# A change to a kernel

A Trainium2 kernel in raw Bass. Each change is traced through the code before it is run; then its result is given, and at the end why.

## The inputs

From the reference program:

~~~python
kernel_name = 'mk_gnn_ffn_d1_gnn_r8_42f988'
_drawn_inputs = setup_inputs
def setup_inputs(seed: int=0):
    np.random.seed(seed)
    _w = jnp.asarray
    def _rec_inputs():
        import jax
        import jax.numpy as jnp
        _gk = jax.random.key(seed)
        x = -0.0006008 + 1.001 * jax.random.normal(jax.random.fold_in(_gk, 1), (6250, 256), jnp.float32)
        src = jax.random.randint(jax.random.fold_in(_gk, 2), (100000,), 0, 6250, jnp.int32)
        dst = jax.random.randint(jax.random.fold_in(_gk, 3), (100000,), 0, 6250, jnp.int32)
        _o = jnp.argsort(dst, stable=True)
        src = src[_o]
        dst = dst[_o]
        return (x, src, dst)
    x, src, dst = _rec_inputs()
    def _L0_gnn_setup():
        import jax, jax.numpy as jnp
        import numpy as np
        N_NODES = 1250
        key = jax.random.key(seed)
        k1, k2, k3, k4 = jax.random.split(key, 4)
        h = jax.random.normal(k1, (N_NODES, 256), dtype=jnp.float32)
        edge_index = jax.random.randint(k2, (2, 40000), 0, N_NODES, dtype=jnp.int64)
        W = jax.random.normal(k3, (256, 512), dtype=jnp.float32) * (1.0 / np.sqrt(512.0))
        b = jax.random.normal(k4, (256,), dtype=jnp.float32) * 0.01
        return {'h': h, 'edge_index': edge_index, 'W': W, 'b': b}
    _L0_gnn_all = _L0_gnn_setup()
    _L0_gnn_in = {k: v for k, v in _L0_gnn_all.items() if k in ('W', 'b')}
    del _L0_gnn_all
    def _L0_ffn_setup():
        import jax, jax.numpy as jnp
        import numpy as np
        E = 8
        K = 2
        D = 256
        H = 512
        DOUT = 256
        EPS = 1e-05
        key = jax.random.key(seed)
        ks = jax.random.split(key, 9)
        s = 0.02
        return {'x': jax.random.normal(ks[0], (4, 1024, D), jnp.float32), 'gamma': 1.0 + 0.05 * jax.random.normal(ks[1], (D,), jnp.float32), 'beta': 0.05 * jax.random.normal(ks[2], (D,), jnp.float32), 'Wr': 0.01 * jax.random.normal(ks[3], (D, E), jnp.float32), 'br': jnp.zeros((E,), jnp.float32), 'W1': s * jax.random.normal(ks[4], (E, D, H), jnp.float32), 'b1': s * jax.random.normal(ks[5], (E, H), jnp.float32), 'W2': s * jax.random.normal(ks[6], (E, H, DOUT), jnp.float32), 'b2': s * jax.random.normal(ks[7], (E, DOUT), jnp.float32)}
    _L0_ffn_all = _L0_ffn_setup()
    _L0_ffn_in = {k: v for k, v in _L0_ffn_all.items() if k in ('gamma', 'beta', 'Wr', 'br', 'W1', 'b1', 'W2', 'b2')}
    del _L0_ffn_all
    return {'x': x, 'src': src, 'dst': dst, 'L0_gnn_W': _L0_gnn_in['W'], 'L0_gnn_b': _L0_gnn_in['b'], 'L0_ffn_gamma': _L0_ffn_in['gamma'], 'L0_ffn_beta': _L0_ffn_in['beta'], 'L0_ffn_Wr': _L0_ffn_in['Wr'], 'L0_ffn_br': _L0_ffn_in['br'], 'L0_ffn_W1': _L0_ffn_in['W1'], 'L0_ffn_b1': _L0_ffn_in['b1'], 'L0_ffn_W2': _L0_ffn_in['W2'], 'L0_ffn_b2': _L0_ffn_in['b2']}
def setup_inputs(seed=0):
    import zlib
    import numpy as np
    out = dict(_drawn_inputs(seed))
    spreads = {'L0_ffn_br': (0.0, 0.1)}
    factors = {'L0_gnn_b': 7.441,
     'L0_ffn_gamma': 7.443,
     'L0_ffn_beta': 6.444,
     'L0_ffn_b1': 8.0,
     'L0_ffn_b2': 5.237}
    for name, (base, spread) in spreads.items():
        noise = np.random.default_rng([zlib.crc32(name.encode()), seed]).standard_normal(out[name].shape)
        drawn = base * np.exp(spread * noise) if base else spread * noise
        out[name] = jnp.asarray(drawn.astype(out[name].dtype))
    for name, factor in factors.items():
        out[name] = (out[name] * factor).astype(out[name].dtype)
    return out
~~~

## The kernel

This version passes the check below. Parts that the changes do not touch are left out, as marked.

~~~python
from contextlib import ExitStack
import concourse.bass as bass
from concourse import mybir
F32 = mybir.dt.float32
BF16 = mybir.dt.bfloat16
I32 = mybir.dt.int32
U32 = mybir.dt.uint32
ALU = mybir.AluOpType
ACT = mybir.ActivationFunctionType
AX_X = mybir.AxisListType.X
ds = bass.ds
P = 128
CREDIT = 16
EPS = 1e-5
class Event:
    def __init__(self, nc, name, per=1, credit_by=None):
        self.sem = nc.alloc_semaphore(name)
        self.per, self.done, self.credit = per, 0, 0
        if credit_by is not None:
            self.credit = per
            credit_by.sem_inc(self.sem, per)
    def inc(self, instruction):
        instruction.then_inc(self.sem, 1)
        self.done += 1
        return self.done
    def wait(self, engine, n=None, round=0, back=0, apart=False):
        n = self.per if n is None else n
        value = round * self.per + (n + self.credit - back * self.per)
        if apart and not isinstance(round, int):
            value = engine.to_reg(value)
            engine.wait_ge(self.sem, 1)
        engine.wait_ge(self.sem, value)
class Chain(Event):
    def begin(self, round=0):
        self.done, self.round = 0, round
    def then(self, engine, instruction, apart=False):
        n = self.inc(instruction)
        self.wait(engine, n, self.round, apart=apart)
        return n
    def end(self):
        assert self.done == self.per, (self.done, self.per)
def build(nc, x, src, dst, gnn_w, gnn_b, gamma, beta, wr, br, w1, b1, w2, b2, out):
    pe, dve, act, pool, sp = nc.tensor, nc.vector, nc.scalar, nc.gpsimd, nc.sync
    N, D = x.shape
    (E,) = src.shape
    X, _, H = w1.shape
    DO = w2.shape[2]
    DC = D // P
    HC = H // P
    NT = -(-N // P)
    ET = -(-E // P)
    TAIL = N - (NT - 1) * P
    B = 7
    NB = NT // B
    assert NT == B * NB and NB % 2 == 1 and D == 256 and DO == D and H == 512 and X == 8
    SPR = 17
    STEPS = SPR * NT
    assert STEPS >= ET + NT - 1
    HALF = 9
    SB = STEPS // B
    assert SB * B == STEPS and SB <= P
    TABLE = STEPS - NT + 1
    FIRSTS = ET - 1
    ROW = D + 4
    QUEUE = (NT + 1) * P
    IDLE = X * QUEUE
    TRASH = IDLE + P
    QROWS = TRASH + 2 * P
    QUEUE_TILES = (2 * N + X * (P - 1)) // P
    PAIRS = -(-QUEUE_TILES // 2)
    QT = 2 * PAIRS + 4
    OUT_ROWS = out.shape[0]
    assert OUT_ROWS >= N + P and OUT_ROWS >= NT * P
    def sb(name, shape, dt=F32):
        return nc.alloc_sbuf_tensor(name, shape, dt)
    g_rows = nc.dram_tensor("g_rows", (NT * P, D), F32).ap()
    src_tab = nc.dram_tensor("src_tab", (TABLE * P,), I32).ap()
    dst_tab = nc.dram_tensor("dst_tab", (TABLE * P,), I32).ap()
    b1_new = nc.dram_tensor("b1_new", (X, H), F32).ap()
    queue = nc.dram_tensor("queue", (QROWS, ROW), F32).ap()
    w1_sb = sb("w1_sb", [P, X, DC, H])
    region = sb("region", [P, X * HC * DO])
    xall = sb("xall", [P, NT, D])
    GW = D + 1
    acc = sb("acc", [P, NT * GW])
    acc3 = acc[:, :].rearrange("p (t c) -> p t c", t=NT)
    pay = sb("pay", [P, 2, B, ROW])
    pairbuf = sb("pairbuf", [P, 4, D])
    rowsb, trsb = pairbuf[:, 0:2, :], pairbuf[:, 2:4, :]
    wgt = sb("wgt", [P, 2 * DC, D])
    ident = sb("ident", [P, P])
    ones = sb("ones", [P, P])
    tri_b = sb("tri_b", [P, P], BF16)
    ones_b = sb("ones_b", [P, P], BF16)
    iota = sb("iota", [P, P])
    pcol = sb("pcol", [P, 1])
    pcol_i = sb("pcol_i", [P, 1], I32)
    gb_row = sb("gb_row", [1, D])
    n_row = sb("n_row", [1, STEPS], I32)
    mv = sb("mv", [P, B, 2])
    rstd = sb("rstd", [P, NT])
    nmr = sb("nmr", [P, NT])
    b1_col = sb("b1_col", [P, X * HC])
    b1_sb = sb("b1_sb", [X * HC, P])
    stats = sb("stats", [P, B, 6])
    sd = sb("sd", [P, B])
    idx_a = sb("idx_a", [P, HALF], I32)
    idx_b = sb("idx_b", [P, SPR - HALF], I32)
    wr_sb = sb("wr_sb", [P, DC, X])
    br_row = sb("br_row", [1, X])
    gam = sb("gam", [P, DC])
    bet = sb("bet", [P, DC])
    def at(base, offset, *shape):
        n = 1
        for s in shape:
            n *= s
        v = base[:, offset:offset + n]
        if len(shape) == 2:
            v = v.rearrange("p (a b) -> p a b", a=shape[0])
        return v, offset + n
    pay_flat = pay[:, :, :, :].rearrange("p a b c -> p (a b c)")
    fst_i, o = at(region, 0, FIRSTS)
# ... lines 123 to 128 left out
    RELW = STEPS + SPR
    assert o <= X * HC * DO - RELW
    rel, _ = at(region, X * HC * DO - RELW, RELW)
    grow, o = at(region, 0, SPR, GW)
    hot_a, o = at(region, o, HALF, P)
    hot_b, o = at(region, o, SPR - HALF, P)
    assert o <= X * HC * DO - RELW
    w2_sb = region[:, :].rearrange("p (e k o) -> p e k o", e=X, k=HC)
    iota_i, o = at(pay_flat, 0, STEPS)
    iota_f, o = at(pay_flat, o, STEPS)
# ... lines 139 to 142 left out
    pad_i = pairbuf[:, 0:4, :].rearrange("p a b -> p (a b)")[0:1, 0:8 * P].rearrange("p (a b) -> p a b", a=2).bitcast(I32)
    w1_flat = w1_sb[:, :, :, :].rearrange("p e c h -> p (e c h)")
    stage = [at(w1_flat, k * B * D, B, D)[0] for k in range(2)]
    LATE = -(-2 * B * D // (DC * H))
    psum = [nc.alloc_psum_tensor(f"psum{n}", [P, 512], F32) for n in range(8)]
    def sem(name):
        return nc.alloc_semaphore(name)
    c_dve = Chain(nc, "c_dve")
    c_dve.begin()
    c_dve.per = 0
    c_pool = Chain(nc, "c_pool")
    c_pool.begin()
    c_pool.per = 0
    c_pe = Chain(nc, "c_pe")
    c_pe.begin()
    c_pe.per = 0
    c_act = Chain(nc, "c_act")
    c_act.begin()
    c_act.per = 0
    s_edges, s_fst, s_small, s_gw, s_w1 = (sem(n) for n in ("s_edges", "s_fst", "s_small", "s_gw", "s_w1"))
    act.dma_start(src_tab[0:E], src[:]).then_inc(s_edges, 16)
    act.dma_start(dst_tab[0:E], dst[:]).then_inc(s_edges, 16)
    act.dma_start(fst_i[0:1, :], dst[P:E:P].unsqueeze(0), allow_slow_non_contiguous=True).then_inc(s_fst, 16)
    act.dma_start(wg_sb[:, :, :], gnn_w.rearrange("(o p) i -> p o i", p=P)).then_inc(s_gw, 16)
    act.dma_start(gb_row[:, :], gnn_b.unsqueeze(0)).then_inc(s_small, 16)
    act.dma_start(gam[:, :], gamma.rearrange("(c p) -> p c", p=P), allow_slow_non_contiguous=True).then_inc(s_small, 16)
    act.dma_start(bet[:, :], beta.rearrange("(c p) -> p c", p=P), allow_slow_non_contiguous=True).then_inc(s_small, 16)
    act.dma_start(wr_sb[:, :, :], wr.rearrange("(c p) e -> p c e", p=P)).then_inc(s_small, 16)
    act.dma_start(br_row[:, :], br.unsqueeze(0)).then_inc(s_small, 16)
    act.dma_start(b1_sb[:, :], b1.rearrange("e (k p) -> (e k) p", p=P)).then_inc(s_small, 16)
    pool.iota(iota_i, [[1, STEPS]], channel_multiplier=0)
    t_iota = c_pool.inc(pool.iota(pcol_i[:, :], [[0, 1]], channel_multiplier=1))
    step_i = sb("step_i", [P, B], I32)
    t_step = c_pool.inc(pool.iota(step_i[:, :], [[SB, B]], channel_multiplier=1))
    t_zeros = c_pool.inc(pool.memset(acc[:, :], 0.0))
    PADN = TABLE * P - E
    dve.memset(pad_i[:, 0, :], 0)
    t_pad = c_dve.inc(dve.memset(pad_i[:, 1, :], 2 * NT * P))
    c_dve.wait(sp, t_pad)
    sp.dma_start(src_tab[E:E + PADN].unsqueeze(0), pad_i[:, 0, 0:PADN]).then_inc(s_edges, 16)
    sp.dma_start(dst_tab[E:E + PADN].unsqueeze(0), pad_i[:, 1, 0:PADN]).then_inc(s_edges, 16)
    t_tail = c_dve.inc(dve.memset(xall[96:P, NT - 1, :], 0.0))
    dve.memset(ones[:, :], 1.0)
    dve.memset(ones_b[:, :], 1.0)
# ... lines 187 to 189 left out
    c_dve.then(dve, dve.tensor_copy(pcol[:, :], pcol_i[:, :]))
    dve.tensor_scalar(ident[:, :], iota[:, :], pcol[:, 0:1], None, ALU.is_equal)
    bound = sb("bound", [P, 1])
    dve.tensor_scalar(bound[:, :], pcol[:, :], float(P), float(P), ALU.mult, ALU.add)
    t_const = c_dve.inc(dve.tensor_scalar(tri_b[:, :], iota[:, :], pcol[:, 0:1], None, ALU.is_gt))
    s_x, s_tail = [sem("s_x0"), sem("s_x1")], sem("s_tail")
    for b in range(NB):
        if b == 1:
            c_dve.wait(sp, t_tail)
            sp.dma_start(xall[0:TAIL, NT - 1, :], x[(NT - 1) * P:N, :]).then_inc(s_tail, 16)
        if b >= 2:
            sp.wait_ge(s_x[b % 2], 16 * (b // 2))
        t0, t1 = b * B, min((b + 1) * B, NT - 1)
        sp.dma_start(xall[:, t0:t1, :], x[t0 * P:t1 * P, :].rearrange("(t p) d -> p t d", p=P)).then_inc(s_x[b % 2], 16)
    for e in range(LATE, X):
        sp.dma_start(w1_sb[:, e, :, :], w1[e].rearrange("(c p) h -> p c h", p=P)).then_inc(s_w1, 16)
    c_dve.wait(pe, t_const)
    pe.wait_ge(s_gw, 16)
    for c in range(2 * DC):
        for o_ in range(2):
            i = pe.transpose(psum[4 + c // 2][:, (c % 2) * D + o_ * P:(c % 2) * D + (o_ + 1) * P],
                             wg_sb[:, o_, c * P:(c + 1) * P], ident[:, :])
    t = c_pe.inc(i)
    c_pe.wait(dve, t)
    for g in range(DC):
        i = dve.tensor_copy(wgt[:, 2 * g:2 * g + 2, :].rearrange("p a b -> p (a b)"), psum[4 + g][:, :])
    t_wgt = c_dve.inc(i)
    dve.wait_ge(s_fst, 16)
    t_fst = c_dve.inc(dve.tensor_copy(fst_f[0:1, :], fst_i[0:1, :]))
    c_dve.wait(pe, t_fst)
    pe.matmul(psum[0][0:NT, 0:512], ones[0:1, 0:NT], fst_f[0:1, 0:512], start=True, stop=True)
    t = c_pe.inc(pe.matmul(psum[1][0:NT, 0:FIRSTS - 512], ones[0:1, 0:NT], fst_f[0:1, 512:FIRSTS], start=True, stop=True))
    c_pe.wait(dve, t)
    c_dve.wait(dve, t_const)
    dve.tensor_scalar(below[0:NT, 0:512], psum[0][0:NT, 0:512], bound[0:NT, 0:1], None, ALU.is_lt)
    c_dve.then(dve, dve.tensor_scalar(below[0:NT, 512:FIRSTS], psum[1][0:NT, 0:FIRSTS - 512], bound[0:NT, 0:1], None, ALU.is_lt))
    key = sb("key", [P, 1])
    c_dve.then(dve, dve.tensor_reduce(key[0:NT, :], below[0:NT, :], AX_X, ALU.add))
    c_dve.then(dve, dve.tensor_tensor(key[0:NT, :], key[0:NT, :], pcol[0:NT, :], ALU.add))
    t = c_dve.inc(dve.tensor_scalar(passed[0:NT, :], iota_f[0:NT, :], key[0:NT, 0:1], None, ALU.is_gt))
    c_dve.wait(pe, t)
    pe.matmul(psum[0][0:1, 0:512], ones[0:NT, 0:1], passed[0:NT, 0:512], start=True, stop=True)
    pe.matmul(psum[1][0:1, 0:STEPS - 512], ones[0:NT, 0:1], passed[0:NT, 512:STEPS], start=True, stop=True)
    for b in range(B):
        m = pe.matmul(psum[2][0:SB, b:b + 1], passed[0:NT, b * SB:(b + 1) * SB], ones[0:NT, 0:1], start=True, stop=True)
    t = c_pe.inc(m)
    c_pe.wait(dve, t)
    last = float(NT - 1)
    dve.tensor_scalar(n_row[0:1, 0:512], psum[0][0:1, 0:512], last, None, ALU.min)
    t_nrow = c_dve.inc(dve.tensor_scalar(n_row[0:1, 512:STEPS], psum[1][0:1, 0:STEPS - 512], last, None, ALU.min))
    n_col, step_col, e_col, e_idx = sb("n_col", [P, B]), sb("step_col", [P, B]), sb("e_col", [P, B]), sb("e_idx", [P, B], I32)
    c_pool.wait(dve, t_step)
    dve.tensor_copy(step_col[:, :], step_i[:, :])
    c_dve.then(dve, dve.tensor_scalar(n_col[0:SB, :], psum[2][0:SB, 0:B], last, None, ALU.min))
    c_dve.then(dve, dve.tensor_tensor(e_col[0:SB, :], step_col[0:SB, :], n_col[0:SB, :], ALU.subtract))
    t = c_dve.inc(dve.tensor_copy(e_idx[0:SB, :], e_col[0:SB, :]))
    t_ncol = c_dve.inc(dve.tensor_scalar(n_col[0:SB, :], n_col[0:SB, :], float(P), None, ALU.mult))
    c_dve.wait(pool, t)
    pool.wait_ge(s_edges, 64)
    s_tab = sem("s_tab")
    for k, tab in enumerate((src_tab, dst_tab)):
        tiles = tab.rearrange("(a b) -> a b", b=P)
        for b in range(B):
            pool.indirect_dma_start(tab_i[0:SB, k * B + b, :], None, tiles,
                                    bass.IndirectOffsetOnAxis(e_idx[0:SB, b:b + 1], 0)).then_inc(s_tab, 16)
    pool.wait_ge(s_tab, 16 * 2 * B)
    c_dve.wait(pool, t_ncol)
    c_pool.then(pool, pool.tensor_copy(tab_f[0:SB, :, :], tab_i[0:SB, :, :]))
    t_tabf = c_pool.inc(pool.tensor_tensor(tab_f[0:SB, B:2 * B, :], tab_f[0:SB, B:2 * B, :],
                                           n_col[0:SB, :].unsqueeze(2).broadcast_to([SB, B, P]), ALU.subtract))
    s_g = [sem("s_g0"), sem("s_g1")]
    ln = Chain(nc, "ln_dve", per=5)
    ln_sd = Event(nc, "ln_sd")
    n_h = Event(nc, "n_h", B)
    n_tr = Event(nc, "n_tr", B)
    n_cp = Event(nc, "n_cp", B)
    n_mm = Event(nc, "n_mm", B)
    n_g = Event(nc, "n_g", B)
    for k in range(2):
        act.sem_inc(s_g[k], CREDIT)
    def tile_stats(b, j):
        return dve.bn_stats(stats[:, j, :], xall[:, ds(b * B + j, 1), :].rearrange("p a d -> p (a d)"))
    def scales(b, stats_done):
        ln.begin(b)
        ln.then(dve, stats_done, apart=True)
        for j in range(B):
            i = dve.bn_aggr(mv[:, j, :], stats[:, j, :])
        ln.then(dve, i)
        t = ln.inc(dve.tensor_scalar(sd[:, :], mv[:, :, 1], EPS, None, ALU.add))
        ln.wait(act, t, b)
        ln_sd.inc(act.activation(sd[:, :], sd[:, :], ACT.Sqrt))
        ln_sd.wait(dve, 1, b)
        r = rstd[:, ds(b * B, B)]
        ln.then(dve, dve.reciprocal(r, sd[:, :]))
        ln.inc(dve.scalar_tensor_tensor(nmr[:, ds(b * B, B)], mv[:, :, 0], -1.0, r, ALU.mult, ALU.mult))
        ln.end()
    def norm(b, par, landed, staged):
        ln.wait(act, None, b)
        for j in range(B + 2):
            if j < B:
                if j >= 2:
                    n_tr.wait(act, j - 1, b)
                n_h.inc(act.activation(rowsb[:, j % 2, :], xall[:, ds(b * B + j, 1), :].rearrange("p a d -> p (a d)"), ACT.Identity,
                                       bias=nmr[:, ds(b * B + j, 1)], scale=rstd[:, ds(b * B + j, 1)]))
                n_h.wait(pe, j + 1, b)
                if j >= 2:
                    n_cp.wait(pe, j - 1, b)
                for c in range(DC):
                    i = pe.transpose(psum[j % 2][:, c * P:(c + 1) * P], rowsb[:, j % 2, c * P:(c + 1) * P], ident[:, :])
                n_tr.inc(i)
                n_tr.wait(dve, j + 1, b)
                if j >= 2:
                    n_mm.wait(dve, j - 1, b)
                n_cp.inc(dve.tensor_copy(trsb[:, j % 2, :], psum[j % 2][:, 0:D]))
            if landed is not None:
                if j == 0:
                    dve.wait_ge(s_x[1 - par], landed)
                if j < (B + 1) // 2:
                    for q in range(2 * j, min(2 * j + 2, B)):
                        last_stats = tile_stats(b + 1, q)
                elif j == (B + 1) // 2:
                    scales(b + 1, last_stats)
            if 1 <= j <= B:
                q = j - 1
                n_cp.wait(pe, q + 1, b)
                if q >= 2:
                    n_g.wait(pe, q - 1, b)
                for c in range(DC):
                    i = pe.matmul(psum[2 + q % 2][:, 0:D], trsb[:, q % 2, c * P:(c + 1) * P], wgt[:, DC + c, :],
                                  start=(c == 0), stop=(c == DC - 1))
                n_mm.inc(i)
            if j >= 2:
                q = j - 2
                if q == 0:
                    act.wait_ge(s_g[par], staged)
                n_mm.wait(act, q + 1, b)
                n_g.inc(act.copy(stage[par][:, q, :], psum[2 + q % 2][:, 0:D]))
        n_g.wait(act, B, b)
        act.dma_start(g_rows[ds(b * (B * P), B * P), :].rearrange("(t p) d -> p t d", p=P), stage[par]).then_inc(s_g[par], 16)
    dve.wait_ge(s_tail, 16)
    dve.wait_ge(s_x[0], 16)
    for j in range(B):
        i = tile_stats(0, j)
    scales(0, i)
    c_dve.wait(pe, t_wgt)
    dve.wait_ge(s_edges, 64)
    act.wait_ge(s_edges, 64)
    with nc.Fori(0, NB // 2) as r:
        norm(r * 2, 0, r * 16 + 16, r * 16 + CREDIT)
        norm(r * 2 + 1, 1, r * 16 + 32, r * 16 + CREDIT)
    c_pool.wait(pe, t_tabf)
    groups = [(0, 4), (4, B)]
    for k in range(2):
        for g, (lo, hi) in enumerate(groups):
            for b in range(lo, hi):
                i = pe.transpose(psum[4 + 2 * k + g][:, (b - lo) * SB:(b - lo + 1) * SB], tab_f[0:SB, k * B + b, :], ident[0:SB, 0:SB])
    t = c_pe.inc(i)
    norm(NB - 1, 0, None, 16 * (NB // 2) + CREDIT)
    c_pe.wait(dve, t)
    dve.memset(rel[:, STEPS:RELW], -1.0)
    dve.memset(srcs[:, STEPS:RELW], 0)
    for g, (lo, hi) in enumerate(groups):
        dve.tensor_copy(srcs[:, lo * SB:hi * SB], psum[4 + g][:, 0:(hi - lo) * SB])
        i = dve.tensor_copy(rel[:, lo * SB:hi * SB], psum[6 + g][:, 0:(hi - lo) * SB])
    t_rel = c_dve.inc(i)
    step_mm = Event(nc, "step_mm", SPR, credit_by=pe)
    step_add = Event(nc, "step_add", SPR, credit_by=dve)
# ... lines 357 to 364 left out
    own_add = Event(nc, "own_add", credit_by=dve)
    got = [sem(f"got{k}") for k in range(SPR)]
    BANKS = 4
    def one_hot(out_t, first, n):
        return dve.tensor_tensor(out_t, iota[:, :].unsqueeze(1).broadcast_to([P, n, P]),
                                 rel[:, ds(first, n)].unsqueeze(2).broadcast_to([P, n, P]), ALU.is_equal)
    c_dve.wait(dve, t_rel)
    t_ones = c_dve.inc(dve.memset(grow[:, :, D:GW], 1.0))
# ... lines 373 to 375 left out
    c_dve.wait(act, t_rel)
    idx_a_up.inc(act.copy(idx_a[:, :], srcs[:, 0:HALF]))
    idx_b_up.inc(act.copy(idx_b[:, :], srcs[:, HALF:SPR]))
    c_dve.wait(pe, t_ones)
    c_dve.wait(pool, t_rel)
    pool.wait_ge(s_g[0], 16 * (NB // 2 + 1) + CREDIT)
    pool.wait_ge(s_g[1], 16 * (NB // 2) + CREDIT)
    sp.wait_ge(s_g[0], 16 * (NB // 2 + 1) + CREDIT)
    sp.wait_ge(s_g[1], 16 * (NB // 2) + CREDIT)
    s_w1_late = sem("s_w1_late")
    for e in range(LATE):
        sp.dma_start(w1_sb[:, e, :, :], w1[e].rearrange("(c p) h -> p c h", p=P)).then_inc(s_w1_late, 16)
    pe.wait_ge(s_w1, 16 * (X - LATE))
    pe.wait_ge(s_small, 16 * 6)
    act.wait_ge(s_small, 16 * 6)
    dve.wait_ge(s_small, 16 * 6)
    for c in range(DC):
        pe.matmul(psum[6][0:1, 0:X], bet[:, c:c + 1], wr_sb[:, c, :], start=(c == 0), stop=False)
    pe.matmul(psum[6][0:1, 0:X], ones[0:1, 0:1], br_row[0:1, :], start=False, stop=True)
    for e in [*range(LATE, X), *range(LATE)]:
        if e == 0:
            pe.wait_ge(s_w1_late, 16 * LATE)
        for k in range(HC):
            for c in range(DC):
                i = pe.matmul(psum[7][:, e * HC + k:e * HC + k + 1], w1_sb[:, e, c, k * P:(k + 1) * P], bet[:, c:c + 1],
                              start=(c == 0), stop=(c == DC - 1))
    t = c_pe.inc(i)
    c_pe.wait(act, t)
    t_col = c_act.inc(act.copy(b1_col[:, :], psum[7][:, 0:X * HC]))
    c_act.wait(pe, t_col)
    t_b1 = c_pe.inc(pe.transpose(psum[6][0:X * HC, P:2 * P], b1_col[:, :], ident[:, :]))
    c_pe.wait(dve, t_b1)
    dve.tensor_copy(br_row[0:1, :], psum[6][0:1, 0:X])
    for c in range(DC):
        dve.tensor_scalar(wr_sb[:, c, :], wr_sb[:, c, :], gam[:, c:c + 1], None, ALU.mult)
    t_b1 = c_dve.inc(dve.tensor_tensor(b1_sb[:, :], b1_sb[:, :], psum[6][0:X * HC, P:2 * P], ALU.add))
    for e in range(X):
        for c in range(DC):
            i = act.mul(w1_sb[:, e, c, :], w1_sb[:, e, c, :], gam[:, c:c + 1])
    t_w1 = c_act.inc(i)
    s_b1 = sem("s_b1")
    c_dve.wait(sp, t_b1)
    sp.dma_start(b1_new.rearrange("e (k p) -> (e k) p", p=P), b1_sb[:, :]).then_inc(s_b1, 16)
    with nc.Fori(0, NT) as r:
        first = r * SPR
        hot_a_free, hot_b_free = HALF, SPR
        step_mm.wait(dve, hot_b_free, r, back=1)
        hot_b_up.inc(one_hot(hot_b, first + HALF, SPR - HALF))
        own_h.inc(act.activation(rowsb[:, 0, :], xall[:, ds(r, 1), :].rearrange("p a d -> p (a d)"), ACT.Identity,
                                 bias=nmr[:, ds(r, 1)], scale=rstd[:, ds(r, 1)]))
        for k in range(SPR):
            if k in (0, HALF):
                (idx_a_up if k < HALF else idx_b_up).wait(pool, 1, r)
            step_mm.wait(pool, k + 1, r, back=1, apart=True)
            idx = idx_a[:, k:k + 1] if k < HALF else idx_b[:, k - HALF:k - HALF + 1]
            pool.indirect_dma_start(grow[:, k, 0:D], None, g_rows, bass.IndirectOffsetOnAxis(idx, 0)).then_inc(got[k], 16)
            bank = psum[k % BANKS]
            pe.wait_ge(got[k], r * 16 + 16)
# ... lines 434 to 441 left out
            hot = hot_a[:, k, :] if k < HALF else hot_b[:, k - HALF, :]
            step_mm.inc(pe.matmul(bank[:, 0:GW], hot, grow[:, k, :], start=True, stop=True))
            window = dve.value_load(n_row[0:1, ds(first + k, 1)], min_val=0, max_val=NT - 1)
            sums = acc3[:, ds(window, 1), :].rearrange("p a c -> p (a c)")
# ... lines 446 to 525 left out
    BUFS = 3
# ... lines 527 to 541 left out
    SCATTERS = 16 * 2 * B
    ch = Chain(nc, "router_dve", per=18)
    def features(b, buf):
        g_st.begin(b)
        tile = lambda v, j: v[:, ds(b * B + j, 1), :].rearrange("p a d -> p (a d)")
# ... lines 547 to 550 left out
        g_st.wait(sp, t, b)
        sp.dma_start(out[ds(b * (B * P), B * P), :].rearrange("(t p) d -> p t d", p=P), xall[:, ds(b * B, B), :]).then_inc(s_out, 16)
        for j in range(B):
            i = dve.bn_stats(stats[:, j, :], tile(xall, j))
        g_st.then(dve, i, apart=True)
# ... lines 556 to 563 left out
        g_xh.wait(dve, 1, b, back=1)
# ... lines 565 to 569 left out
        g_sent.wait(act, 1, b, back=BUFS)
        for j in range(B):
            i = act.activation(payload[buf][:, j, 0:D], tile(xall, j), ACT.Identity, bias=nm[:, j:j + 1], scale=rr[:, j:j + 1])
        g_xh.inc(i)
    def logits(b, buf):
        g_xh.wait(pe, 1, b)
        for j in range(B + 1):
# ... lines 577 to 586 left out
            if j >= 1:
# ... lines 588 to 592 left out
                g_lg.inc(pe.matmul(cols, ones[0:1, :], br_row[0:1, :], start=False, stop=True))
    def route(b, buf):
        ch.begin(b)
        g_lg.wait(dve, B, b)
# ... lines 597 to 599 left out
        ch.then(dve, i, apart=True)
# ... lines 601 to 624 left out
        ch.then(dve, dve.tensor_tensor(wb, ex, wa, ALU.mult), apart=True)
# ... lines 626 to 638 left out
        ch.wait(pool, t, b)
        g_xh.wait(pool, 1, b, apart=True)
        for j in range(B):
            for s in range(2):
# ... lines 643 to 646 left out
        ch.end()
    c_dve.wait(pe, t_b1)
    g_sent.credit = BUFS
    sp.sem_inc(g_sent.sem, BUFS)
# ... lines 651 to 664 left out
    xt, hid, gel, ysb = [None] * 2, [None] * 2, [None] * 2, [None] * 2
    for p_ in range(2):
        qrow[p_], o = at(acc, o, ROW)
        xt[p_], o = at(acc, o, D)
# ... lines 669 to 674 left out
    begin, o = at(acc, o, QT)
# ... lines 676 to 684 left out
    pslot_i = sb("pslot_i", [P, X], I32)
    g_xt.wait(sp, B, NB - 1)
    s_b2 = sem("s_b2")
    sp.wait_ge(s_b1, 16)
    sp.dma_start(b1_bc, b1_new.unsqueeze(0).broadcast_to([P, X, H])).then_inc(s_b2, 16)
    sp.dma_start(b2_bc, b2.unsqueeze(0).broadcast_to([P, X, DO])).then_inc(s_b2, 16)
    c3 = Chain(nc, "c3")
    c3.begin()
# ... lines 693 to 716 left out
    c3.then(dve, dve.scalar_tensor_tensor(off_i, eq_, float(QUEUE), begin, ALU.mult, ALU.add))
    t_tab = c3.then(dve, dve.tensor_scalar(ew_i, eq_, float(X - 1), None, ALU.min))
    c3.wait(sp, t_tab)
    c3.wait(pe, t_tab)
# ... lines 721 to 723 left out
    for k in range(BUFS):
        sp.wait_ge(s_sc[k], SCATTERS * len(range(k, NB, BUFS)))
    f_tx = Event(nc, "f_tx")
    f_xt = Event(nc, "f_xt")
    f_m1 = Event(nc, "f_m1")
    f_hb = Event(nc, "f_hb")
# ... lines 730 to 734 left out
    f_sa = Event(nc, "f_sa", credit_by=pool)
    f_sa.credit = 2
    pool.sem_inc(f_sa.sem, 1)
    s_ld = [sem("s_ld0"), sem("s_ld1")]
    s_add = sem("s_add")
    w_chain = Chain(nc, "w_chain")
    y_chain = Chain(nc, "y_chain")
    tok_idx = sb("tok_idx", [P, 2], I32)
    XT, HID, HT, Y = (0, 1), (2, 3), (4, 5), (6, 7)
    def load_rows(j, par):
        row = sp.value_load(off_i[0:1, ds(j, 1)], min_val=0, max_val=IDLE)
        sp.dma_start(qrow[par], queue[ds(row, P), :]).then_inc(s_ld[par], 16)
    def rows_t(j, par, loads):
        pe.wait_ge(s_ld[par], loads)
        for c in range(DC):
            i = pe.transpose(psum[XT[par]][:, c * P:(c + 1) * P], qrow[par][:, c * P:(c + 1) * P], ident[:, :])
        f_tx.inc(i)
        f_tx.wait(dve, 1, j)
        f_xt.inc(dve.tensor_copy(xt[par], psum[XT[par]][:, 0:D]))
    def weights(j, par, loads):
        dve.wait_ge(s_ld[par], loads)
        dve.tensor_copy(tokens[:, ds(j, 1)], qrow[par][:, D:D + 1])
        w_chain.begin(j)
        w_chain.then(dve, dve.tensor_scalar(wcol[:, ds(j, 1)], qrow[par][:, D + 1:D + 2], eq_[:, ds(j, 1)],
                                            qrow[par][:, D + 2:D + 3], ALU.is_equal, ALU.mult))
        f_w.inc(dve.tensor_scalar(wcol[:, ds(j, 1)], wcol[:, ds(j, 1)], qrow[par][:, D + 3:D + 4], None, ALU.add))
    def layer1(j, par):
        expert = pe.value_load(ew_i[0:1, ds(j, 1)], min_val=0, max_val=X - 1)
        f_xt.wait(pe, 1, j)
        for c in range(DC):
            i = pe.matmul(psum[HID[par]][:, :], xt[par][:, c * P:(c + 1) * P],
                          w1_sb[:, ds(expert, 1), c, :].rearrange("p a h -> p (a h)"), start=(c == 0), stop=(c == DC - 1))
        f_m1.inc(i)
    def bias1(j, par):
        expert = dve.value_load(ew_i[0:1, ds(j, 1)], min_val=0, max_val=X - 1)
        f_m1.wait(dve, 1, j)
        f_hb.inc(dve.tensor_tensor(hid[par], psum[HID[par]][:, :],
                                   b1_bc[:, ds(expert, 1), :].rearrange("p a h -> p (a h)"), ALU.add))
    def next_load(j, par, after):
        f_w.wait(sp, 1, after)
        f_tx.wait(sp, 1, after, apart=True)
        load_rows(j, par)
    load_rows(0, 0)
    load_rows(1, 1)
    g_xt.wait(pe, B, NB - 1)
    g_rk.wait(pe, 1, NB - 1)
    ch.wait(pe, None, NB - 1)
    dve.wait_ge(s_b2, 32)
    for j in range(2):
        rows_t(j, j, 16)
        weights(j, j, 16)
        next_load(j + 2, j, j)
    c_act.wait(pe, t_w1)
    layer1(0, 0)
    bias1(0, 0)
    pe.wait_ge(s_w2, 16 * X)
    pool.wait_ge(s_out, 16 * (NB + 1))
    with nc.Fori(0, PAIRS) as r:
        for par in range(2):
            j = r * 2 + par
            f_hb.wait(pe, 1, j)
            for k in range(HC):
                i = pe.transpose(psum[HT[par]][:, k * P:(k + 1) * P], hid[par][:, k * P:(k + 1) * P], ident[:, :])
            f_th.inc(i)
            f_th.wait(act, 1, j)
# ... lines 800 to 804 left out
            f_ge.wait(pe, 1, j)
            for k in range(HC):
                i = pe.matmul(psum[Y[par]][:, 0:DO], gel[par][:, k * P:(k + 1) * P],
                              w2_sb[:, ds(expert_p, 1), k, :].rearrange("p a o -> p (a o)"), start=(k == 0), stop=(k == HC - 1))
            f_m2.inc(i)
            weights(j + 2, par, r * 16 + 32)
# ... lines 811 to 813 left out
            f_m2.wait(dve, 1, j)
            y_chain.begin(j)
            y_chain.then(dve, dve.tensor_tensor(ysb[par], psum[Y[par]][:, 0:DO],
                                                b2_bc[:, ds(expert_v, 1), :].rearrange("p a o -> p (a o)"), ALU.add))
            dve.tensor_copy(tok_idx[:, par:par + 1], tokens[:, ds(j, 1)])
            f_ys.inc(dve.tensor_scalar(ysb[par], ysb[par], wcol[:, ds(j, 1)], None, ALU.mult))
            f_ys.wait(pool, 1, j, apart=True)
            pool.indirect_dma_start(out, bass.IndirectOffsetOnAxis(tok_idx[:, par:par + 1], 0), ysb[par], None,
                                    compute_op=ALU.add).then_inc(s_add, 16)
# ... lines 823 to 826 left out
    sp.wait_ge(s_add, 16 * 2 * PAIRS)
    sp.wait_ge(s_out, 16 * (NB + 1))
_INS = ['x', 'src', 'dst', 'L0_gnn_W', 'L0_gnn_b', 'L0_ffn_gamma', 'L0_ffn_beta', 'L0_ffn_Wr', 'L0_ffn_br',
        'L0_ffn_W1', 'L0_ffn_b1', 'L0_ffn_W2', 'L0_ffn_b2']
def kernel(**inputs):
# ... lines 832 to 837 left out
    for name in _INS:
        a = _np.ascontiguousarray(inputs[name])
        arrays[f"in_{name}_dram"] = a
        args.append(nc.dram_tensor(f"in_{name}_dram", a.shape, _mybir.dt.from_np(a.dtype), kind="ExternalInput").ap())
    n, d = inputs['x'].shape
    rows = (-(-n // P) + 1) * P
    args.append(nc.dram_tensor("out_dram", (rows, d), _mybir.dt.float32, kind="ExternalOutput").ap())
# ... lines 845 to 848 left out
~~~

## The check

Each version is built for the chip and then run in the instruction-level simulator with its race detector on. The run must end, and the outputs must be finite and agree with the reference within bounds. A version can fail by a data race, a semaphore race, a deadlock, NaN or inf, wrong values, a read of memory that it has not written, or a refusal by the build. The simulator fills memory that was never written with NaN and refuses most reads of bytes that still belong to an earlier tile.

## Change 1, to the kernel above

~~~diff
--- before.py
+++ after.py
@@ -100,8 +100,8 @@
     mv = sb("mv", [P, B, 2])
     rstd = sb("rstd", [P, NT])
     nmr = sb("nmr", [P, NT])
-    b1_col = sb("b1_col", [P, X * HC])
-    b1_sb = sb("b1_sb", [X * HC, P])
+    beta_at = sb("beta_at", [P, DC, X * X])
+    b1_sb = sb("b1_sb", [X, H])
     stats = sb("stats", [P, B, 6])
     sd = sb("sd", [P, B])
     idx_a = sb("idx_a", [P, HALF], I32)
@@ -156,9 +156,6 @@
     c_pe = Chain(nc, "c_pe")
     c_pe.begin()
     c_pe.per = 0
-    c_act = Chain(nc, "c_act")
-    c_act.begin()
-    c_act.per = 0
     s_edges, s_fst, s_small, s_gw, s_w1 = (sem(n) for n in ("s_edges", "s_fst", "s_small", "s_gw", "s_w1"))
     act.dma_start(src_tab[0:E], src[:]).then_inc(s_edges, 16)
     act.dma_start(dst_tab[0:E], dst[:]).then_inc(s_edges, 16)
@@ -169,7 +166,7 @@
     act.dma_start(bet[:, :], beta.rearrange("(c p) -> p c", p=P), allow_slow_non_contiguous=True).then_inc(s_small, 16)
     act.dma_start(wr_sb[:, :, :], wr.rearrange("(c p) e -> p c e", p=P)).then_inc(s_small, 16)
     act.dma_start(br_row[:, :], br.unsqueeze(0)).then_inc(s_small, 16)
-    act.dma_start(b1_sb[:, :], b1.rearrange("e (k p) -> (e k) p", p=P)).then_inc(s_small, 16)
+    act.dma_start(b1_sb[:, :], b1).then_inc(s_small, 16)
     pool.iota(iota_i, [[1, STEPS]], channel_multiplier=0)
     t_iota = c_pool.inc(pool.iota(pcol_i[:, :], [[0, 1]], channel_multiplier=1))
     step_i = sb("step_i", [P, B], I32)
@@ -214,6 +211,24 @@
     for g in range(DC):
         i = dve.tensor_copy(wgt[:, 2 * g:2 * g + 2, :].rearrange("p a b -> p (a b)"), psum[4 + g][:, :])
     t_wgt = c_dve.inc(i)
+    ln = Chain(nc, "ln_dve", per=5)
+    ln_sd = Event(nc, "ln_sd")
+    def tile_stats(b, j):
+        return dve.bn_stats(stats[:, j, :], xall[:, ds(b * B + j, 1), :].rearrange("p a d -> p (a d)"))
+    def scales(b, stats_done):
+        ln.begin(b)
+        ln.then(dve, stats_done, apart=True)
+        for j in range(B):
+            i = dve.bn_aggr(mv[:, j, :], stats[:, j, :])
+        ln.then(dve, i)
+        t = ln.inc(dve.tensor_scalar(sd[:, :], mv[:, :, 1], EPS, None, ALU.add))
+        ln.wait(act, t, b)
+        ln_sd.inc(act.activation(sd[:, :], sd[:, :], ACT.Sqrt))
+        ln_sd.wait(dve, 1, b)
+        r = rstd[:, ds(b * B, B)]
+        ln.then(dve, dve.reciprocal(r, sd[:, :]))
+        ln.inc(dve.scalar_tensor_tensor(nmr[:, ds(b * B, B)], mv[:, :, 0], -1.0, r, ALU.mult, ALU.mult))
+        ln.end()
     dve.wait_ge(s_fst, 16)
     t_fst = c_dve.inc(dve.tensor_copy(fst_f[0:1, :], fst_i[0:1, :]))
     c_dve.wait(pe, t_fst)
@@ -227,6 +242,11 @@
     c_dve.then(dve, dve.tensor_reduce(key[0:NT, :], below[0:NT, :], AX_X, ALU.add))
     c_dve.then(dve, dve.tensor_tensor(key[0:NT, :], key[0:NT, :], pcol[0:NT, :], ALU.add))
     t = c_dve.inc(dve.tensor_scalar(passed[0:NT, :], iota_f[0:NT, :], key[0:NT, 0:1], None, ALU.is_gt))
+    dve.wait_ge(s_tail, 16)
+    dve.wait_ge(s_x[0], 16)
+    for j in range(B):
+        i = tile_stats(0, j)
+    scales(0, i)
     c_dve.wait(pe, t)
     pe.matmul(psum[0][0:1, 0:512], ones[0:NT, 0:1], passed[0:NT, 0:512], start=True, stop=True)
     pe.matmul(psum[1][0:1, 0:STEPS - 512], ones[0:NT, 0:1], passed[0:NT, 512:STEPS], start=True, stop=True)
@@ -258,85 +278,71 @@
     t_tabf = c_pool.inc(pool.tensor_tensor(tab_f[0:SB, B:2 * B, :], tab_f[0:SB, B:2 * B, :],
                                            n_col[0:SB, :].unsqueeze(2).broadcast_to([SB, B, P]), ALU.subtract))
     s_g = [sem("s_g0"), sem("s_g1")]
-    ln = Chain(nc, "ln_dve", per=5)
-    ln_sd = Event(nc, "ln_sd")
-    n_h = Event(nc, "n_h", B)
-    n_tr = Event(nc, "n_tr", B)
-    n_cp = Event(nc, "n_cp", B)
-    n_mm = Event(nc, "n_mm", B)
-    n_g = Event(nc, "n_g", B)
+    n_h = Event(nc, "n_h", 2 * B)
+    n_tr = Event(nc, "n_tr", 2 * B)
+    n_cp = Event(nc, "n_cp", 2 * B)
+    n_mm = Event(nc, "n_mm", 2 * B)
+    n_g = Event(nc, "n_g", 2 * B)
+    for ev, eng in ((n_cp, dve), (n_mm, pe), (n_g, act)):
+        ev.credit = 2
+        eng.sem_inc(ev.sem, 2)
     for k in range(2):
         act.sem_inc(s_g[k], CREDIT)
-    def tile_stats(b, j):
-        return dve.bn_stats(stats[:, j, :], xall[:, ds(b * B + j, 1), :].rearrange("p a d -> p (a d)"))
-    def scales(b, stats_done):
-        ln.begin(b)
-        ln.then(dve, stats_done, apart=True)
+    def tile_h(r, s, t):
+        if t >= 2:
+            n_tr.wait(act, s - 1, r)
+        n_h.inc(act.activation(rowsb[:, s % 2, :], xall[:, ds(r * (2 * B) + s, 1), :].rearrange("p a d -> p (a d)"), ACT.Identity,
+                               bias=nmr[:, ds(r * (2 * B) + s, 1)], scale=rstd[:, ds(r * (2 * B) + s, 1)]))
+    def tile_transpose(r, s):
+        n_h.wait(pe, s + 1, r)
+        n_cp.wait(pe, s - 1, r)
+        for c in range(DC):
+            i = pe.transpose(psum[s % 2][:, c * P:(c + 1) * P], rowsb[:, s % 2, c * P:(c + 1) * P], ident[:, :])
+        n_tr.inc(i)
+        n_tr.wait(dve, s + 1, r)
+        n_mm.wait(dve, s - 1, r)
+        n_cp.inc(dve.tensor_copy(trsb[:, s % 2, :], psum[s % 2][:, 0:D]))
+    def tile_product(r, s):
+        n_cp.wait(pe, s + 1, r)
+        n_g.wait(pe, s - 1, r)
+        for c in range(DC):
+            i = pe.matmul(psum[2 + s % 2][:, 0:D], trsb[:, s % 2, c * P:(c + 1) * P], wgt[:, DC + c, :],
+                          start=(c == 0), stop=(c == DC - 1))
+        n_mm.inc(i)
+    def norm(r, half, last=False):
+        b = r * 2 + half
         for j in range(B):
-            i = dve.bn_aggr(mv[:, j, :], stats[:, j, :])
-        ln.then(dve, i)
-        t = ln.inc(dve.tensor_scalar(sd[:, :], mv[:, :, 1], EPS, None, ALU.add))
-        ln.wait(act, t, b)
-        ln_sd.inc(act.activation(sd[:, :], sd[:, :], ACT.Sqrt))
-        ln_sd.wait(dve, 1, b)
-        r = rstd[:, ds(b * B, B)]
-        ln.then(dve, dve.reciprocal(r, sd[:, :]))
-        ln.inc(dve.scalar_tensor_tensor(nmr[:, ds(b * B, B)], mv[:, :, 0], -1.0, r, ALU.mult, ALU.mult))
-        ln.end()
-    def norm(b, par, landed, staged):
-        ln.wait(act, None, b)
-        for j in range(B + 2):
-            if j < B:
-                if j >= 2:
-                    n_tr.wait(act, j - 1, b)
-                n_h.inc(act.activation(rowsb[:, j % 2, :], xall[:, ds(b * B + j, 1), :].rearrange("p a d -> p (a d)"), ACT.Identity,
-                                       bias=nmr[:, ds(b * B + j, 1)], scale=rstd[:, ds(b * B + j, 1)]))
-                n_h.wait(pe, j + 1, b)
-                if j >= 2:
-                    n_cp.wait(pe, j - 1, b)
-                for c in range(DC):
-                    i = pe.transpose(psum[j % 2][:, c * P:(c + 1) * P], rowsb[:, j % 2, c * P:(c + 1) * P], ident[:, :])
-                n_tr.inc(i)
-                n_tr.wait(dve, j + 1, b)
-                if j >= 2:
-                    n_mm.wait(dve, j - 1, b)
-                n_cp.inc(dve.tensor_copy(trsb[:, j % 2, :], psum[j % 2][:, 0:D]))
-            if landed is not None:
+            s = half * B + j
+            if not last or j + 2 < B:
+                tile_h(r, s + 2, 2)
+            if not last or j + 1 < B:
+                tile_transpose(r, s + 1)
+            tile_product(r, s)
+            if not last:
                 if j == 0:
-                    dve.wait_ge(s_x[1 - par], landed)
-                if j < (B + 1) // 2:
-                    for q in range(2 * j, min(2 * j + 2, B)):
-                        last_stats = tile_stats(b + 1, q)
-                elif j == (B + 1) // 2:
+                    dve.wait_ge(s_x[1 - half], r * 16 + 16 * (half + 1))
+                for q in range(3 * j, min(3 * j + 3, B)):
+                    last_stats = tile_stats(b + 1, q)
+                if j == 3:
                     scales(b + 1, last_stats)
-            if 1 <= j <= B:
-                q = j - 1
-                n_cp.wait(pe, q + 1, b)
-                if q >= 2:
-                    n_g.wait(pe, q - 1, b)
-                for c in range(DC):
-                    i = pe.matmul(psum[2 + q % 2][:, 0:D], trsb[:, q % 2, c * P:(c + 1) * P], wgt[:, DC + c, :],
-                                  start=(c == 0), stop=(c == DC - 1))
-                n_mm.inc(i)
-            if j >= 2:
-                q = j - 2
-                if q == 0:
-                    act.wait_ge(s_g[par], staged)
-                n_mm.wait(act, q + 1, b)
-                n_g.inc(act.copy(stage[par][:, q, :], psum[2 + q % 2][:, 0:D]))
-        n_g.wait(act, B, b)
-        act.dma_start(g_rows[ds(b * (B * P), B * P), :].rearrange("(t p) d -> p t d", p=P), stage[par]).then_inc(s_g[par], 16)
-    dve.wait_ge(s_tail, 16)
-    dve.wait_ge(s_x[0], 16)
-    for j in range(B):
-        i = tile_stats(0, j)
-    scales(0, i)
+                if j == B - 3:
+                    ln.wait(act, None, b + 1)
+            if j == 0:
+                act.wait_ge(s_g[half], r * 16 + CREDIT)
+            n_mm.wait(act, s + 1, r)
+            n_g.inc(act.copy(stage[half][:, j, :], psum[2 + s % 2][:, 0:D]))
+        n_g.wait(act, s + 1, r)
+        act.dma_start(g_rows[ds(b * (B * P), B * P), :].rearrange("(t p) d -> p t d", p=P), stage[half]).then_inc(s_g[half], 16)
     c_dve.wait(pe, t_wgt)
     dve.wait_ge(s_edges, 64)
     act.wait_ge(s_edges, 64)
+    ln.wait(act, None, 0)
+    tile_h(0, 0, 0)
+    tile_h(0, 1, 1)
+    tile_transpose(0, 0)
     with nc.Fori(0, NB // 2) as r:
-        norm(r * 2, 0, r * 16 + 16, r * 16 + CREDIT)
-        norm(r * 2 + 1, 1, r * 16 + 32, r * 16 + CREDIT)
+        norm(r, 0)
+        norm(r, 1)
     c_pool.wait(pe, t_tabf)
     groups = [(0, 4), (4, B)]
     for k in range(2):
@@ -344,7 +350,7 @@
             for b in range(lo, hi):
                 i = pe.transpose(psum[4 + 2 * k + g][:, (b - lo) * SB:(b - lo + 1) * SB], tab_f[0:SB, k * B + b, :], ident[0:SB, 0:SB])
     t = c_pe.inc(i)
-    norm(NB - 1, 0, None, 16 * (NB // 2) + CREDIT)
+    norm(NB // 2, 0, last=True)
     c_pe.wait(dve, t)
     dve.memset(rel[:, STEPS:RELW], -1.0)
     dve.memset(srcs[:, STEPS:RELW], 0)
@@ -387,35 +393,30 @@
         sp.dma_start(w1_sb[:, e, :, :], w1[e].rearrange("(c p) h -> p c h", p=P)).then_inc(s_w1_late, 16)
     pe.wait_ge(s_w1, 16 * (X - LATE))
     pe.wait_ge(s_small, 16 * 6)
-    act.wait_ge(s_small, 16 * 6)
     dve.wait_ge(s_small, 16 * 6)
+    c_dve.then(dve, dve.memset(beta_at[:, :, :], 0.0))
+    for c in range(DC):
+        i = dve.tensor_copy(beta_at[:, c, 0:X * X:X + 1], bet[:, c:c + 1].broadcast_to([P, X]))
+    t = c_dve.inc(i)
+    c_dve.wait(pe, t)
     for c in range(DC):
         pe.matmul(psum[6][0:1, 0:X], bet[:, c:c + 1], wr_sb[:, c, :], start=(c == 0), stop=False)
     pe.matmul(psum[6][0:1, 0:X], ones[0:1, 0:1], br_row[0:1, :], start=False, stop=True)
     for e in [*range(LATE, X), *range(LATE)]:
         if e == 0:
             pe.wait_ge(s_w1_late, 16 * LATE)
-        for k in range(HC):
-            for c in range(DC):
-                i = pe.matmul(psum[7][:, e * HC + k:e * HC + k + 1], w1_sb[:, e, c, k * P:(k + 1) * P], bet[:, c:c + 1],
-                              start=(c == 0), stop=(c == DC - 1))
+        for c in range(DC):
+            i = pe.matmul(psum[7][0:X, :], beta_at[:, c, e * X:(e + 1) * X], w1_sb[:, e, c, :],
+                          start=(e == LATE and c == 0), stop=(e == LATE - 1 and c == DC - 1))
     t = c_pe.inc(i)
-    c_pe.wait(act, t)
-    t_col = c_act.inc(act.copy(b1_col[:, :], psum[7][:, 0:X * HC]))
-    c_act.wait(pe, t_col)
-    t_b1 = c_pe.inc(pe.transpose(psum[6][0:X * HC, P:2 * P], b1_col[:, :], ident[:, :]))
-    c_pe.wait(dve, t_b1)
+    c_pe.wait(dve, t)
     dve.tensor_copy(br_row[0:1, :], psum[6][0:1, 0:X])
     for c in range(DC):
         dve.tensor_scalar(wr_sb[:, c, :], wr_sb[:, c, :], gam[:, c:c + 1], None, ALU.mult)
-    t_b1 = c_dve.inc(dve.tensor_tensor(b1_sb[:, :], b1_sb[:, :], psum[6][0:X * HC, P:2 * P], ALU.add))
-    for e in range(X):
-        for c in range(DC):
-            i = act.mul(w1_sb[:, e, c, :], w1_sb[:, e, c, :], gam[:, c:c + 1])
-    t_w1 = c_act.inc(i)
+    t_b1 = c_dve.inc(dve.tensor_tensor(b1_sb[:, :], b1_sb[:, :], psum[7][0:X, :], ALU.add))
     s_b1 = sem("s_b1")
     c_dve.wait(sp, t_b1)
-    sp.dma_start(b1_new.rearrange("e (k p) -> (e k) p", p=P), b1_sb[:, :]).then_inc(s_b1, 16)
+    sp.dma_start(b1_new, b1_sb[:, :]).then_inc(s_b1, 16)
     with nc.Fori(0, NT) as r:
         first = r * SPR
         hot_a_free, hot_b_free = HALF, SPR
@@ -750,7 +751,8 @@
             i = pe.transpose(psum[XT[par]][:, c * P:(c + 1) * P], qrow[par][:, c * P:(c + 1) * P], ident[:, :])
         f_tx.inc(i)
         f_tx.wait(dve, 1, j)
-        f_xt.inc(dve.tensor_copy(xt[par], psum[XT[par]][:, 0:D]))
+        f_xt.inc(dve.tensor_tensor(xt[par].rearrange("p (c t) -> p c t", c=DC), psum[XT[par]][:, 0:D].rearrange("p (c t) -> p c t", c=DC),
+                                   gam[:, :].unsqueeze(2).broadcast_to([P, DC, P]), ALU.mult))
     def weights(j, par, loads):
         dve.wait_ge(s_ld[par], loads)
         dve.tensor_copy(tokens[:, ds(j, 1)], qrow[par][:, D:D + 1])
@@ -784,7 +786,6 @@
         rows_t(j, j, 16)
         weights(j, j, 16)
         next_load(j + 2, j, j)
-    c_act.wait(pe, t_w1)
     layer1(0, 0)
     bias1(0, 0)
     pe.wait_ge(s_w2, 16 * X)
~~~

### Trace

1. Hunks in order.
- H1: `b1_col` goes; `beta_at` [128,2,64] is added; `b1_sb` becomes [8,512].
- H2: `c_act` is removed.
- H3: the `b1` load takes the new shape, still on `s_small`.
- H4, H5: `ln`, `ln_sd`, `tile_stats`, `scales` and the batch-0 statistics move earlier.
- H6: the `n_*` events get per=14; `n_cp`, `n_mm`, `n_g` get credit 2; `norm` becomes a pipeline across batches with a prologue (`rowsb`, `trsb`, psum[0..3], `stage`).
- H7: the last call is `norm(3, 0, last=True)`.
- H8: the beta product goes to `psum[7][0:8,:]`; the gamma scaling of `w1_sb` and act's `s_small` wait are removed.
- H9: `xt` is multiplied by `gam` on DVE.
- H10: `c_act.wait(pe, t_w1)` is removed.

2. Constants. NT=49, B=7, NB=7, three loop trips, LATE = ceil(3584/1024) = 4, STEPS=833, SB=119. A wait value is round·14 + n + credit.

3. Moved statistics (H5). DVE waits on `s_tail` and `s_x[0]` at 16 before reading `xall` tiles 0 to 6. SP's tail load needs `t_tail`, which DVE raises earlier. `c_dve.wait(pe, t)` is written after the block, but `t` is untouched: the loop assigns `i`, and `scales` has its own local `t`. No cycle forms.

4. `n_h` and `n_tr`. The prologue issues h0, h1 and transpose 0. Round r at s issues h at global tile 14r+s+2 and transpose 14r+s+1. `n_h.wait(pe, s + 1, r)` for argument s' is 14r+s'+1, exactly tile g done. `n_tr.wait(act, s - 1, r)` is 14r+s'−1, transpose g−2 done, which frees `rowsb[:, s%2]`. Parity holds since 14 is even. These two events carry no credit and count correctly.

5. `n_cp`, `n_mm`, `n_g` with credit 2. `Event.wait` adds the credit, and the semaphore starts at 2.
- Transpose 0: `n_cp.wait(pe, -1, 0)` is 1, met by the credit.
- Transpose 2: value 3, copy 0 done, freeing psum[0].
- Product 0: `n_cp.wait(pe, 1, 0)` is 3, copy 0 done; `n_g.wait(pe, -1, 0)` is 1.
- Product 2: `n_g` value 3, act copy 0 done, freeing psum[2].
- DVE copy 2: `n_mm.wait(dve, 1, 0)` is 3, product 0 has read `trsb[:,0]`.
- Round 1, product s=0 (g=14): `n_cp` 14+1+2 = 17, fifteen copies done.
- Last call, j=6: `n_g.wait(act, 7, 3)` is 51 = 49 copies + 2.
Is a wait at 1 or 2 ambiguous? The credit is one increment of 2, issued by the same engine ahead of its later increments, so every threshold names one event.

6. Cycle in the pipeline? Act order is h(s+2), copy(s); PE order is transpose(s+1), product(s). h(s+2) needs transpose s from the previous step; transpose(s+1) needs h(s+1) and copy s−1; product s needs act copy s−2. At j=3 act's Sqrt follows h(s+2) and waits on DVE, whose copy(s+1) needs only transpose(s+1) and product(s−1). Every edge points backwards.

7. Scales for the next batch. `range(3*j, min(3*j+3, 7))` covers 0–2, 3–5, 6; `scales` runs at j=3. `ln.wait(act, None, b + 1)` at j=4 is 5(b+1)+5. The first h of the next batch is s+2 at j=5, after that wait. `s_x[1 - half]` values are 16r+16 and 16r+32, as before; `s_g[half]` waits 16r+16, and the last call waits 64 on `s_g[0]`. In the last call h stops at s=6 (tile 48), within `xall`.

8. Prologue against the step-table reads. `psum[0][0:1, 0:512]` and `psum[1][0:1, ...]` are written by the `passed` matmuls and read by DVE: `dve.tensor_scalar(n_row[0:1, 0:512], psum[0][0:1, 0:512], ...)`, then `t_nrow` on psum[1], then `n_col` from psum[2]. The next PE write into psum[0] is `tile_transpose(0, 0)`, covering all 128 partitions, columns 0 to 255. What orders it after the DVE read?
- Before the change, `scales(0, i)` came after these reads on DVE. Act's `ln.wait(act, None, 0)` therefore covered them, and PE waited on `n_h`.
- After the change, `scales(0, i)` is issued before `c_pe.wait(dve, t)` and the `n_row` reads. `ln` reaches 5 before DVE reads psum[0].
- PE's waits before transpose 0: `c_dve.wait(pe, t_wgt)`, a tick raised earlier than the `passed` tick; `n_h` 1; `n_cp` 1, met by `dve.sem_inc(n_cp.sem, 2)`.
- Act's waits before h0: `s_edges` 64, whose pad loads follow only `t_pad`, and `ln` 5. Neither follows `t_nrow`.

9. Does the credit close it? The DVE `sem_inc` stands after the `n_row` reads in program order. It is not attached to an instruction with `then_inc`. The Trainium skill, "PSUM — Partial Sum Buffer", classes semaphore operations as sequencer-only, and states that the sequencer waits only for earlier instructions to be dispatched, so such an increment does not signal completion. The increment alone closes nothing. However, DVE's own waits sit between: `c_dve.then(dve, ...)` on the `n_col` instruction makes the DVE sequencer wait on `c_dve` until `n_col` completes, and a second `then` follows for `e_col`. The `c_dve` count awaited includes the `t_nrow` increment, so the psum[1] read and the psum[2] read have completed before the `sem_inc` is issued. The psum[0] read has no increment of its own; it precedes the `t_nrow` instruction on a queue that the same page calls strict FIFO, with PE observing a tick two waits later. This corrects step 8: PE's `n_cp.wait(pe, -1, 0)` at value 1 can pass only after DVE's credit, which comes after these waits. Transposes 0 and 1 and product 0 all follow that wait.

10. `rowsb` and the pad source. `pad_i` aliases `pairbuf`; act and DVE keep `wait_ge(s_edges, 64)` ahead of h0 and copy 0.

11. Beta product (H8). The strided copy fills columns 0, 9, …, 63 after the memset, ordered by `then`. Slice `e*8:(e+1)*8` holds beta at local column e, so row e of `psum[7][0:8,:]` receives beta·W1[e]. Order e = 4..7, 0..3: start at e=4, c=0; stop at e=3, c=1. Output is 512 fp32, one bank. psum[6] and psum[7] were last read by the `rel` copies, which precede tick `t` that PE waits on. The add reads one PSUM input and `b1_sb` on partitions 0 to 7. PE writes to psum[6] finish before `c_pe.wait(dve, t)`.

12. Removed waits. Act no longer reads `gam` in the printed lines, so `s_small` is not needed there. `own_h` writes `rowsb[:, 0]`, last read by transpose 48; act's `n_g.wait` at 51 covers it. `layer1` reads `w1_sb` on PE, which waited on `s_w1` and `s_w1_late`. Lines 434–441 and 446–525 are left out. SBUF grows by 512 + 2048 − 128 − 512 = 1920 bytes per partition; the total cannot be formed.

13. H9. The transposed tile has feature c·128+p on partition p, matching `gam[p, c]`; one PSUM input, fp32. Scaling x̂ rows equals scaling W1 rows, and the router reads the unscaled payload with scaled `wr_sb`.

14. Weighing. The counts agree and no cycle was found. The riskiest new access is `tile_transpose(0, 0)` writing psum[0] after the `n_row` read, closed by `n_cp.wait(pe, s - 1, r)` on DVE's credit behind the `c_dve.then` waits. A data race there and SBUF space remain the residual risks. The forecast is a pass.

Verdict before the run: it passes the check (chance of passing: 62 in 100).

### Result

The version passed the check.

## Why change 1 passed

A near version failed with a data race:

~~~text
RaceCondition: Single-core race (core 0)
WRITE(beta_at) without proper synchronization with prior op WRITE(beta_at) which is DVE instruction #203, but this WRITE is only synchronized with DVE instructions through #200.
Prior Instruction I-1130 : DVE Memset wait:S[s_small]>=96 out=[dt.float32@beta_at_set:[[128, 128], [1, 128]]] mode=Const constant=0 
Current Instruction I-1131 : DVE TensorCopy out=[dt.float32@beta_at_set:[[128, 128], [9, 8]]] in=[dt.float32@bet_set:[[2, 128], [0, 8]]] 
~~~

From that version to this one:

~~~diff
--- before.py
+++ after.py
@@ -395,5 +395,5 @@
     pe.wait_ge(s_small, 16 * 6)
     dve.wait_ge(s_small, 16 * 6)
-    dve.memset(beta_at[:, :, :], 0.0)
+    c_dve.then(dve, dve.memset(beta_at[:, :, :], 0.0))
     for c in range(DC):
         i = dve.tensor_copy(beta_at[:, c, 0:X * X:X + 1], bet[:, c:c + 1].broadcast_to([P, X]))
~~~

The easiest place to break is the new `beta_at` buffer, which DVE writes twice in a row. The memset zeroes all 128 elements of each partition. Then `dve.tensor_copy(beta_at[:, c, 0:X * X:X + 1], ...)` puts beta into columns 0, 9, …, 63 of each `c` slice, bytes that the memset also writes.

The line that keeps it right is `c_dve.then(dve, dve.memset(beta_at[:, :, :], 0.0))`. `Chain.then` attaches an increment to the memset and makes DVE wait for that count before the copies are issued.

The near version had a bare `dve.memset`. Its message names the pair: I-1130, the Memset over `[[128, 128], [1, 128]]`, and I-1131, the TensorCopy with step 9 and count 8. The copy was synchronized with DVE instructions only through #200, while the memset is #203.

The deciding rule comes from the message: two overlapping DVE writes need a wait or an explicit drain between them, and queue order does not count. The Trainium skill, "VectorE: DVE Perf Modes", reports a same-engine read-after-write without a semaphore as unsafe on trn2, but does not say this for write-after-write. Whether the bare memset would zero beta columns on a chip is not run.

The trace in hindsight. Step 11 holds the line that the near version tests ("after the memset, ordered by `then`"), though step 14 ranked the `psum[0]` write of `tile_transpose(0, 0)` as the riskiest access instead. The counts of steps 5 and 7 (1, 3, 17, 51, 64) and the 1920 bytes of step 12 recount correctly.

Step 9 closed the first `n_row` read of `psum[0]` by taking FIFO queue order as completion order, an inference. Step 12 rested partly on left-out lines for act's use of `s_small` data. The result settles both remaining doubts, the `psum[0]` race and SBUF space, for the build and the simulator only.

To carry over. When a change adds a buffer that DVE clears with a memset and then partly overwrites, check that the memset, or a DVE compute instruction after it, carries an increment that DVE itself waits on before the overwriting instruction, or that an explicit drain stands between the two. The race detector does not accept program order on DVE for overlapping writes.
